# A change to a kernel

A Trainium2 kernel in raw Bass. Each change is traced through the code before it is run; then its result is given, and at the end why.

## The inputs

From the reference program:

~~~python
kernel_name = 'mk_adj_preln_d2_adj_r2_13f6dd'
~~~

The reference program's inputs, by name, type and shape:

~~~text
x: float32 [2048, 512]
adj: float32 [2048, 2048]
L0_gnn_adj_scaling_factor: float32 []
L0_gnn_weight: float32 [512, 512]
L0_gnn_wgt_alpha: float32 []
L0_gnn_act_alpha: float32 []
L0_gnn_act_alpha2: float32 []
~~~

## The kernel

This version passes the check below. Parts that the changes do not touch are left out, as marked.

~~~python
import numpy as np
import concourse.bass as bass
from concourse import mybir
from contextlib import ExitStack
P = 128
N = 2048
D = 512
T = N // P
KD = D // P
W = N // 2
B = W // P
UNITS = 2 * T
PAIR = 2 * N
RING = 6
EARLY = 6
ACT_LEVELS = 2 ** 4 - 1
WGT_LEVELS = 2 ** 3 - 1
SA = 256.0
SG = 256.0
SZ = 32.0
GROUPS = (0, 2, 6, 10, T)
LATE_GROUPS = (0, 13, 15, T)
MAGIC = 1.5 * 2.0 ** 23
EPS = 1e-5
ACT_COPIES = 4
def gnn_kernel(nc, x, adj, adj_scale, weight, wgt_alpha, act_alpha, act_alpha2, out):
    f32, f16 = mybir.dt.float32, mybir.dt.float16
    ALU, ACT = mybir.AluOpType, mybir.ActivationFunctionType
    ds = bass.ds
    ctx = ExitStack()
    with ctx:
        def sb(name, cols, dt=f32):
            return ctx.enter_context(nc.sbuf_tensor(name, [P, cols], dt))
        def pb(name, cols, dt=f32):
            return ctx.enter_context(nc.psum_tensor(name, [P, cols], dt))
        def sem(name):
            return ctx.enter_context(nc.semaphore(name))
        at = sb("at", T * PAIR, f16)
        feat = sb("feat", T * D)
        featp = feat[:, :].bitcast(f16)
        small = sb("small", T * D, f16)
        a_in = sb("a_in", 4 * W)
        zp = a_in[:, :].bitcast(f16)
        split = sb("split", 2 * 2 * W, f16)
        splitf = split[:, :].bitcast(f32)
        tmp = sb("tmp", 2 * D)
        junk = tmp[:, 0:D].bitcast(f16)
        ident = sb("ident", P, f16)
        ident32 = sb("ident32", P)
        mean_of = sb("mean_of", P)
        scal = sb("scal", 4)
        rec = sb("rec", 4)
        cst = sb("cst", 8)
# ... lines 54 to 62 left out
        nt2 = sb("nt2", 2 * T)
        rowsum = sb("rowsum", UNITS)
# ... lines 65 to 68 left out
        wstat = sb("wstat", 4)
        def late(tile, off, cols, dt):
            v = at[:, tile * PAIR + off:tile * PAIR + off + cols * (2 if dt == f32 else 1)]
            return v.bitcast(f32) if dt == f32 else v
        acc = late(15, 0, N, f32)
# ... lines 74 to 79 left out
        ps_a = pb("ps_a", 2 * D)
        ps_b = pb("ps_b", 2 * D)
        ps_p = pb("ps_p", 2 * D)
        ps_h = pb("ps_h", D)
        ps_m = pb("ps_m", D)
        BANK = [ps_a[:, 0:D], ps_a[:, D:2 * D], ps_b[:, 0:D], ps_b[:, D:2 * D], ps_h[:, :], ps_m[:, :],
                ps_p[:, 0:D], ps_p[:, D:2 * D]]
        def turn_bank(u):
            return ps_a if u < EARLY or u % 2 == 0 else ps_b
        def turn_before(u):
            return u if u <= EARLY else u - 1
        hT_ps_bank = [ps_h[:, :].bitcast(f16), ps_m[:, :].bitcast(f16)]
        def sup_bank(t):
            return ps_b[:, (t % 2) * D:(t % 2 + 1) * D]
        def l0_bank(r):
            return ps_p[:, (r % 2) * D:(r % 2 + 1) * D]
        scal_in = sem("scal_in")
        w_in = [sem("w_in0"), sem("w_in1")]
        x_in = [sem(f"x_in{n}") for n in range(T // 2)]
        a_arr = [sem(f"a_arr{k}") for k in range(RING)]
        s_arr = [sem(f"s_arr{k}") for k in range(4)]
        x1_stored = [sem(f"x1_stored{t}") for t in range(T)]
        x1_back = [sem(f"x1_back{k}") for k in range(4)]
        out_stored = sem("out_stored")
        consts = sem("consts")
        chain = sem("chain")
        magic_set = sem("magic_set")
# ... lines 107 to 121 left out
        sup_out = sem("sup_out")
        sup_clamped = sem("sup_clamped")
        sq_ready = sem("sq_ready")
        turned = sem("turned")
        rs_done = sem("rs_done")
        athi = sem("athi")
        atlo = sem("atlo")
        acc_done = sem("acc_done")
        col_ps = sem("col_ps")
        prod_done = sem("prod_done")
        x1_ready = sem("x1_ready")
        gt_ready = sem("gt_ready")
        ghi = sem("ghi")
        g_ready = sem("g_ready")
# ... lines 136 to 144 left out
        block = ctx.enter_context(nc.Block())
        x_tiles = x.rearrange("(t p) d -> p t d", p=P)
        out_tiles = out.rearrange("(t p) d -> p t d", p=P)
        feat3 = feat[:, :].rearrange("p (t d) -> p t d", d=D)
        at4 = at[:, :].rearrange("p (r two i) -> p r two i", two=2, i=N)
        def unit_in(u):
            k = u % RING
            return a_in[:, k * W:(k + 1) * W] if k < 4 else splitf[:, (k - 4) * W:(k - 3) * W]
        SLOT = (2, 3, 0, 1)
        def sum_in(v):
            k = SLOT[v % 4]
            return a_in[:, k * W:(k + 1) * W]
        def used(v):
            return v - v // T + 1
        def part(k, lo):
            return split[:, (2 * k + lo) * W:(2 * k + lo + 1) * W]
        def at_half(r, lo, h):
            return at[:, r * PAIR + lo * N + h * W:r * PAIR + lo * N + (h + 1) * W]
        def at_block(r, lo, j):
            return at[:, ds(r * PAIR + lo * N + j * P, P)]
        def at_across(h, lo, j):
            return at4[:, B * h:B * (h + 1), lo, j * P:(j + 1) * P]
        def g_part(t, lo):
            return featp[:, ds(t * 2 * D + lo * D, D)]
        def z_part(j, lo):
            if j < B:
                return small[:, (2 * j + lo) * D:(2 * j + lo + 1) * D]
            return zp[:, (2 * (j - B) + lo) * D:(2 * (j - B) + lo + 1) * D]
        def arrivals(u):
            return 16 * (u // RING + 1)
        @block.sync
        def _(sp):
            for h in range(2):
                sp.dma_start(w_raw[:, 2 * h * D:2 * (h + 1) * D].rearrange("p (k d) -> p k d", d=D),
                             weight.rearrange("(k p) d -> p k d", p=P)[:, 2 * h:2 * h + 2, :]).then_inc(w_in[h], 16)
            for n in range(T // 2):
                sp.dma_start(feat3[:, 2 * n:2 * n + 2, :], x_tiles[:, 2 * n:2 * n + 2, :]).then_inc(x_in[n], 16)
            def rows(u):
                sp.dma_start(unit_in(u), adj[(u // 2) * P:(u // 2 + 1) * P, (u % 2) * W:(u % 2 + 1) * W])\
                  .then_inc(a_arr[u % RING], 16)
            def rows_again(u):
                sp.wait_ge(turned, u - RING + 1)
                sp.wait_ge(rs_done, u - RING + 1)
                sp.wait_ge(acc_done, u - RING + 1)
                rows(u)
            def store_x1(t):
                sp.wait_ge(x1_ready, t + 1)
                sp.dma_start(out_tiles[:, t:t + 1, :], feat3[:, t:t + 1, :]).then_inc(x1_stored[t], 16)
            def sums(v):
                h, j = v // T, v % T
                sp.dma_start(sum_in(v), adj[j * P:(j + 1) * P, h * W:(h + 1) * W]).then_inc(s_arr[v % 4], 16)
            def first_sums(v, last_user):
                sp.wait_ge(turned, last_user + 1)
                sp.wait_ge(rs_done, last_user + 1)
                sp.wait_ge(acc_done, last_user + 1)
                sums(v)
            for u in range(RING):
                rows(u)
            for u in range(RING, 2 * RING):
                rows_again(u)
            for r in range(10):
                rows_again(2 * r + 2 * RING)
                rows_again(2 * r + 2 * RING + 1)
                store_x1(r)
            first_sums(0, 26)
            first_sums(1, 27)
            store_x1(10)
            store_x1(11)
            first_sums(2, 30)
            first_sums(3, 31)
            store_x1(12)
            for v in range(4, UNITS):
                if v in (4, 5, 6):
                    store_x1(v + 9)
                sp.wait_ge(slo, v - 3)
                sums(v)
            sp.wait_ge(z_ps, 2 * B)
            for k in range(4):
                for t in range(4 * k, 4 * k + 4):
                    sp.wait_ge(x1_stored[t], 16)
                sp.dma_start(feat3[:, 4 * k:4 * k + 4, :], out_tiles[:, 4 * k:4 * k + 4, :]).then_inc(x1_back[k], 16)
            for t in range(T):
                sp.wait_ge(y_out, t + 1)
                sp.dma_start(out_tiles[:, t:t + 1, :], feat3[:, t:t + 1, :]).then_inc(out_stored, 16)
            sp.wait_ge(out_stored, 16 * T)
        @block.gpsimd
        def _(pool):
            nc.gpsimd.memset(mean_of[:, :], 1.0 / P).then_inc(consts, 1)
            nc.gpsimd.memset(ident32[:, :], 0.0).then_inc(consts, 1)
            pool.wait_ge(consts, 2)
            nc.gpsimd.affine_select(out=ident32[:, :], in_=ident32[:, :], compare_op=ALU.not_equal, fill=1.0,
                                    base=0, pattern=[[-1, P]], channel_multiplier=1).then_inc(consts, 1)
            pool.wait_ge(consts, 3)
            nc.gpsimd.tensor_copy(ident[:, :], ident32[:, :]).then_inc(consts, 1)
            def rows_out(n):
                pool.wait_ge(xq_ready, n + 1)
                if n >= 2:
                    pool.wait_ge(hT_ps, n - 1)
                nc.gpsimd.tensor_scalar(hq[n % 2], xq[n % 2], -MAGIC, 1.0, ALU.add, ALU.mult).then_inc(hq_ready, 1)
            def support_out(m):
                pool.wait_ge(sup_clamped, m + 1)
                nc.gpsimd.tensor_scalar(small[:, 2 * m * D:2 * (m + 1) * D], sq[m % 2], -MAGIC, 1.0,
                                        ALU.add, ALU.mult).then_inc(sq_ready, 1)
            def accumulate(u):
                half = acc[:, (u % 2) * W:(u % 2 + 1) * W]
                pool.wait_ge(a_arr[u % RING], arrivals(u))
                if u < 2:
                    nc.gpsimd.tensor_scalar(half, unit_in(u), 0.0, 1.0, ALU.add, ALU.mult).then_inc(acc_done, 1)
                else:
                    pool.wait_ge(acc_done, u - 1)
                    nc.gpsimd.tensor_tensor(half, half, unit_in(u), ALU.add).then_inc(acc_done, 1)
            for n in range(T // 2):
                rows_out(n)
                if n >= 3:
                    support_out(n - 3)
            for m in range(T // 2 - 3, T // 2):
                support_out(m)
            for u in range(UNITS):
                accumulate(u)
        @block.scalar
        def _(act):
            for n, v in enumerate((adj_scale, wgt_alpha, act_alpha, act_alpha2)):
                act.dma_start(scal[:, n:n + 1], v.partition_broadcast(P)).then_inc(scal_in, 16)
            def root(n, a, b):
                act.wait_ge(var_ready, n)
                nc.scalar.activation(nt1[:, a:b], var[:, a:b], ACT.Sqrt).then_inc(sd_ready, 1)
            def row_sum(u):
                act.wait_ge(a_arr[u % RING], arrivals(u))
                if u:
                    act.wait_ge(rs_done, u)
                nc.scalar.activation(junk, unit_in(u), ACT.Copy, accum_out=rowsum[:, u:u + 1]).then_inc(rs_done, 1)
            def hi_turned(u):
                act.wait_ge(turned, u + 1)
                nc.scalar.activation(at_half(u // 2, 0, u % 2), turn_bank(u)[:, :], ACT.Copy, scale=SA)\
                  .then_inc(athi, 1)
            def normalise(n):
                if 2 * n in GROUPS:
                    act.wait_ge(shift_ready, GROUPS.index(2 * n) + 1)
                if n >= 2:
                    act.wait_ge(hq_ready, n - 1)
                for t in (2 * n, 2 * n + 1):
                    last = nc.scalar.activation(xq[n % 2][:, (t % 2) * D:(t % 2 + 1) * D], feat[:, t * D:(t + 1) * D],
                                                ACT.Relu, bias=shift[:, t:t + 1], scale=rd[:, t:t + 1])
                last.then_inc(xn_ready, 1)
            def copy_transposes(m):
                act.wait_ge(hT_ps, m + 1)
                if m >= 2:
                    act.wait_ge(sup_ps, 2 * (m - 1))
                nc.scalar.activation(hT[m % 2], hT_ps_bank[m % 2], ACT.Copy).then_inc(hT_ready, 1)
            def scale_support(m):
                for t in (2 * m, 2 * m + 1):
                    act.wait_ge(sup_ps, t + 1)
                    if m >= 2:
                        act.wait_ge(sq_ready, m - 1)
                    nc.scalar.activation(sq[m % 2][:, (t % 2) * D:(t % 2 + 1) * D], sup_bank(t), ACT.Identity,
                                         bias=pos_magic, scale=c_sup).then_inc(sup_out, 1)
            def group_root(g):
                root(g + 1, GROUPS[g] + (g > 0), GROUPS[g + 1] + 1)
            act.wait_ge(magic_set, 1)
            group_root(0)
            normalise(0)
            act.wait_ge(c_wgt_ready, 1)
            for h in range(2):
                half = w_raw[:, 2 * h * D:2 * (h + 1) * D]
                nc.scalar.activation(half, half, ACT.Identity, bias=b_wgt, scale=c_wgt).then_inc(w_scaled, 1)
                if h == 0:
                    group_root(1)
# ... lines 312 to 327 left out
            hi_turned(2)
            scale_support(3)
            normalise(6)
            hi_turned(3)
            scale_support(4)
            normalise(7)
            hi_turned(4)
            scale_support(5)
            hi_turned(5)
            scale_support(6)
            scale_support(7)
            for u in range(EARLY):
                row_sum(u)
            for u in range(EARLY, UNITS):
                row_sum(u)
                if u == UNITS - 2:
                    act.wait_ge(col_ps, 1)
                hi_turned(u)
            def late_root(g):
                root(5 + g, 0 if g == 0 else T + LATE_GROUPS[g], T + LATE_GROUPS[g + 1])
            def g_hi(t):
                act.wait_ge(x1_stored[t], 16)
                act.wait_ge(gt_ready, t + 1)
                nc.scalar.activation(g_part(t, 0), tmp[:, (t % 2) * D:(t % 2 + 1) * D], ACT.Relu).then_inc(ghi, 1)
            def sum_hi(v):
                act.wait_ge(sum_ready, v + 1)
                if v >= 2 and (v - 2) % T == T - 1:
                    act.wait_ge(z_ps, B * ((v - 2) // T + 1))
                elif v >= 2:
                    act.wait_ge(half_used, used(v - 2))
                nc.scalar.activation(part(v % 2, 0), sum_in(v), ACT.Copy).then_inc(shi, 1)
            def z_hi(t):
                act.wait_ge(z_ps, t + 1)
                nc.scalar.activation(z_part(t, 0), BANK[t % B], ACT.Copy, scale=cz[:, t:t + 1]).then_inc(zhi, 1)
            late_root(0)
            act.wait_ge(acc_done, UNITS)
            sum_hi(0)
            g_hi(0)
# ... lines 366 to 384 left out
        def _(dve):
            count = [0]
            def link(ins, fill=None):
                ins.then_inc(chain, 1)
                count[0] += 1
                if fill:
                    fill()
                dve.wait_ge(chain, count[0])
            def newton(n, a, b, fill=()):
                fill = list(fill) + [None] * (5 - len(fill))
                s = (lambda t: t[:, a:b])
                dve.wait_ge(sd_ready, n)
                link(nc.vector.reciprocal(s(inv), s(nt1)), fill[0])
                link(nc.vector.tensor_tensor(s(nt2), s(inv), s(inv), ALU.mult), fill[1])
                link(nc.vector.tensor_tensor(s(nt2), s(nt2), s(var), ALU.mult), fill[2])
                link(nc.vector.tensor_scalar(s(nt2), s(nt2), -0.5, 1.5, ALU.mult, ALU.add), fill[3])
                link(nc.vector.tensor_tensor(s(inv), s(inv), s(nt2), ALU.mult), fill[4])
            nc.vector.memset(pos_magic, MAGIC).then_inc(magic_set, 1)
            def stats(t):
                return st[:, 24 + 6 * (t % 4):30 + 6 * (t % 4)]
            def bn(t):
                if t % 2 == 0:
                    dve.wait_ge(x_in[t // 2], 16)
                return nc.vector.bn_stats(stats(t), feat[:, t * D:(t + 1) * D])
            def aggr(n, fill=None):
                for t in (2 * n, 2 * n + 1):
                    last = nc.vector.bn_aggr(mv[:, 2 * t:2 * t + 2], stats(t))
                link(last, fill)
            def group_var(a, b):
                nc.vector.tensor_scalar(var[:, a + 1:b + 1], mv3[:, a:b, 1], EPS, None, ALU.add).then_inc(var_ready, 1)
            def group_scale(n, a, b, fill=()):
                skip = 1 if a else 0
                newton(n, a + skip, b + 1, fill[:5])
                link(nc.vector.tensor_scalar(rd[:, a:b], inv[:, a + 1:b + 1], c_act, None, ALU.mult),
                     fill[5] if len(fill) > 5 else None)
                nc.vector.scalar_tensor_tensor(shift[:, a:b], mv3[:, a:b, 0], -1.0, rd[:, a:b],
                                               ALU.mult, ALU.mult).then_inc(shift_ready, 1)
            def quantise(n):
                dve.wait_ge(xn_ready, n + 1)
                nc.vector.tensor_scalar(xq[n % 2], xq[n % 2], float(ACT_LEVELS), MAGIC, ALU.min, ALU.add)\
                  .then_inc(xq_ready, 1)
            def copy_transposes(m):
                dve.wait_ge(hT_ps, m + 1)
                dve.wait_ge(sup_ps, 2 * (m - 1))
                nc.vector.tensor_copy(hT[m % 2], hT_ps_bank[m % 2]).then_inc(hT_moved, 1)
            def clip_support(m):
                dve.wait_ge(sup_out, 2 * m + 2)
                nc.vector.tensor_scalar(sq[m % 2], sq[m % 2], MAGIC, MAGIC + ACT_LEVELS, ALU.max, ALU.min)\
                  .then_inc(sup_clamped, 1)
            def round_weights(h):
                half = w_raw[:, 2 * h * D:2 * (h + 1) * D]
                dve.wait_ge(w_scaled, h + 1)
                return nc.vector.tensor_scalar(half, half, MAGIC, MAGIC + WGT_LEVELS, ALU.add, ALU.min)
            def weights_out(h):
                nc.vector.tensor_scalar(w_int[:, 2 * h * D:2 * (h + 1) * D], w_raw[:, 2 * h * D:2 * (h + 1) * D],
                                        MAGIC - WGT_LEVELS, -MAGIC, ALU.max, ALU.add).then_inc(w_ready, 1)
            def lo_turned(u):
                dve.wait_ge(athi, u + 1)
                nc.vector.scalar_tensor_tensor(at_half(u // 2, 1, u % 2), turn_bank(u)[:, :], SA,
                                               at_half(u // 2, 0, u % 2), ALU.mult, ALU.subtract).then_inc(atlo, 1)
# ... lines 445 to 450 left out
            bn(0)
            dve.wait_ge(wst_ready, 1)
            dve.wait_ge(wst_ps, 1)
            link(nc.vector.tensor_tensor(wstat[:, 2:3], wstat[:, 0:1], ps_m[:, 0:1], ALU.subtract))
            nc.vector.scalar_tensor_tensor(wstat[:, 3:4], wstat[:, 2:3], wstat[:, 2:3], wstat[:, 1:2],
                                           ALU.mult, ALU.add).then_inc(wst_ready, 1)
            link(bn(1))
            aggr(0)
            dve.wait_ge(wst_ps, 2)
            nc.vector.tensor_scalar(var[:, 0:1], ps_m[:, 1:2], float(D * D) / float(D * D - 1), None, ALU.mult)
            group_var(GROUPS[0], GROUPS[1])
            dve.wait_ge(scal_in, 64)
            link(nc.vector.reciprocal(rec[:, :], scal[:, :]), lambda: bn(2))
            def scales():
                nc.vector.tensor_scalar(c_act, rec[:, 2:3], float(ACT_LEVELS), None, ALU.mult)
                nc.vector.tensor_scalar(c_sup, scal[:, 2:3], scal[:, 1:2], 1.0 / WGT_LEVELS, ALU.mult, ALU.mult)
                nc.vector.tensor_scalar(c_out, rec[:, 0:1], scal[:, 0:1], scal[:, 3:4], ALU.mult, ALU.mult)
            def more_scales():
                nc.vector.tensor_scalar(c_sup, c_sup, rec[:, 3:4], None, ALU.mult)
                nc.vector.tensor_scalar(c_out, c_out, 1.0 / (ACT_LEVELS * SA), None, ALU.mult)
            def weights_scale():
                nc.vector.tensor_scalar(c_wgt, inv[:, 0:1], rec[:, 1:2], float(WGT_LEVELS), ALU.mult, ALU.mult)
            group_scale(1, GROUPS[0], GROUPS[1], [scales, None, more_scales, None, None, weights_scale])
            link(bn(3))
            nc.vector.tensor_scalar(b_wgt, ps_m[:, 0:1], c_wgt, -1.0, ALU.mult, ALU.mult).then_inc(c_wgt_ready, 1)
            aggr(1, lambda: bn(4))
            link(bn(5))
# ... lines 478 to 503 left out
            group_scale(4, GROUPS[3], GROUPS[4])
            lo_turned(1)
            for n in range(ACT_COPIES + 1, T // 2):
                clip_support(n - 3)
                quantise(n)
                copy_transposes(n - 1)
                lo_turned(n - 3)
            copy_transposes(T // 2 - 1)
            clip_support(5)
            lo_turned(5)
            clip_support(6)
            clip_support(7)
            def x1_tile(r):
                dve.wait_ge(prod_done, r + 1)
                xr = feat[:, r * D:(r + 1) * D]
                nc.vector.scalar_tensor_tensor(xr, l0_bank(r), c_out, xr, ALU.mult, ALU.add).then_inc(x1_ready, 1)
                dve.wait_ge(x1_ready, r + 1)
                link(nc.vector.bn_stats(stats(r), xr))
                nc.vector.bn_aggr(mv[:, 2 * r:2 * r + 2], stats(r))
            for r in range(12):
                lo_turned(2 * r + EARLY)
                x1_tile(r)
                lo_turned(2 * r + EARLY + 1)
            def late_var(g):
                a, b = LATE_GROUPS[g], LATE_GROUPS[g + 1]
                link(nc.vector.memset(pause[:, :], 0.0))
                nc.vector.tensor_scalar(var[:, T + a:T + b], mv3[:, a:b, 1], EPS, None, ALU.add).then_inc(var_ready, 1)
            def late_scale(g):
                a, b = LATE_GROUPS[g], LATE_GROUPS[g + 1]
                newton(5 + g, 0 if g == 0 else T + a, T + b)
                if g == 0:
                    link(nc.vector.tensor_tensor(inv[:, 0:T], inv[:, 0:T], mask[:, :], ALU.mult))
                    nc.vector.tensor_scalar(cz[:, :], inv[:, 0:T], 0.5 * SZ / (SA * SG), None, ALU.mult)
                link(nc.vector.scalar_tensor_tensor(rd[:, a:b], inv[:, T + a:T + b], SG, inv[:, a:b],
                                                    ALU.mult, ALU.mult))
            x1_tile(12)
            lo_turned(30)
            lo_turned(31)
            rs3 = rowsum[:, :].rearrange("p (t two) -> p t two", two=2)
            dve.wait_ge(rs_done, UNITS)
            dve.wait_ge(col_ps, 1)
            link(nc.vector.tensor_tensor(nt2[:, 0:T], rs3[:, :, 0], rs3[:, :, 1], ALU.add))
            link(nc.vector.tensor_scalar(nt2[:, 0:T], nt2[:, 0:T], 0.5, 1.0, ALU.mult, ALU.add))
            link(nc.vector.scalar_tensor_tensor(nt2[:, 0:T], ps_m[:, 0:T], 0.5 * P, nt2[:, 0:T],
                                                ALU.mult, ALU.add))
            link(nc.vector.tensor_scalar(mask[:, :], nt2[:, 0:T], 0.0, None, ALU.is_gt))
            nc.vector.tensor_scalar(var[:, 0:T], nt2[:, 0:T], 1e-30, None, ALU.max)
            late_var(0)
            late_scale(0)
            def g_tile(t):
                if t >= 2:
                    dve.wait_ge(g_ready, t - 1)
                nc.vector.tensor_scalar(tmp[:, (t % 2) * D:(t % 2 + 1) * D], feat[:, t * D:(t + 1) * D],
                                        mv3[:, t, 0:1], rd[:, t:t + 1], ALU.subtract, ALU.mult).then_inc(gt_ready, 1)
            def g_low(t):
                dve.wait_ge(ghi, t + 1)
                nc.vector.scalar_tensor_tensor(g_part(t, 1), tmp[:, (t % 2) * D:(t % 2 + 1) * D], 0.0, g_part(t, 0),
                                               ALU.max, ALU.subtract).then_inc(g_ready, 1)
            def sum_unit(v):
                h, j = v // T, v % T
                u = sum_in(v)
                u3 = u.rearrange("p (t i) -> p t i", i=P)
                dve.wait_ge(s_arr[v % 4], 16 * (v // 4 + 1))
                link(nc.vector.scalar_tensor_tensor(u3, u3, SA, at_across(h, 0, j), ALU.mult, ALU.add))
                last = nc.vector.tensor_tensor(u3, u3, at_across(h, 1, j), ALU.add)
                if j // B == h:
                    link(last)
                    diag = u[:, (j % B) * P:(j % B + 1) * P]
                    last = nc.vector.scalar_tensor_tensor(diag, ident[:, :], 2 * SA, diag, ALU.mult, ALU.add)
                last.then_inc(sum_ready, 1)
            def sum_lo(v):
                dve.wait_ge(shi, v + 1)
                nc.vector.tensor_tensor(part(v % 2, 1), sum_in(v), part(v % 2, 0), ALU.subtract).then_inc(slo, 1)
            def z_lo(t):
                dve.wait_ge(zhi, t + 1)
                nc.vector.scalar_tensor_tensor(z_part(t, 1), BANK[t % B], cz[:, t:t + 1], z_part(t, 0),
                                               ALU.mult, ALU.subtract).then_inc(z_ready, 1)
            sum_unit(0)
            g_tile(0)
            sum_lo(0)
            g_low(0)
            sum_unit(1)
            x1_tile(13)
            g_tile(1)
# ... lines 588 to 625 left out
            for t in range(T):
                dve.wait_ge(y_done, t + 1)
                dve.wait_ge(x1_back[t // 4], 16)
                xr = feat[:, t * D:(t + 1) * D]
                nc.vector.scalar_tensor_tensor(xr, BANK[t % 2], 1.0 / (SA * SZ), xr, ALU.mult, ALU.add)\
                  .then_inc(y_out, 1)
        @block.tensor
        def _(pe):
            pe.wait_ge(consts, 4)
            for n, col in enumerate((0, 3)):
                pe.wait_ge(wst_ready, n + 1)
                nc.tensor.matmul(ps_m[:, n:n + 1], mean_of[:, :], wstat[:, col:col + 1], start=True, stop=True)\
                  .then_inc(wst_ps, 1)
            def keep_warm(products):
                for _ in range(products):
                    nc.tensor.matmul(ps_p[:, D:D + P], mean_of[:, :], mean_of[:, :], start=True, stop=True)
            def wait_copied(m):
                if m < ACT_COPIES:
                    pe.wait_ge(hT_ready, m + 1)
                else:
                    pe.wait_ge(hT_moved, m - ACT_COPIES + 1)
            def support(m):
                wait_copied(m)
                for t in (2 * m, 2 * m + 1):
                    if t >= 2:
                        pe.wait_ge(sup_out, t - 1)
                    for k in range(KD):
                        last = nc.tensor.matmul(sup_bank(t), hT[m % 2][:, ((t % 2) * KD + k) * P:((t % 2) * KD + k + 1) * P],
                                                w_int[:, k * D:(k + 1) * D], start=(k == 0), stop=(k == KD - 1))
                    last.then_inc(sup_ps, 1)
            def transpose_rows(n):
                pe.wait_ge(hq_ready, n + 1)
                if n == 1:
                    pe.wait_ge(c_wgt_ready, 1)
                if n >= 2:
                    wait_copied(n - 2)
                for k in range(2 * KD):
                    last = nc.tensor.transpose(hT_ps_bank[n % 2][:, k * P:(k + 1) * P], hq[n % 2][:, k * P:(k + 1) * P],
                                               ident[:, :])
                last.then_inc(hT_ps, 1)
            def turn(u):
                pe.wait_ge(a_arr[u % RING], arrivals(u))
                if turn_before(u):
                    pe.wait_ge(atlo, turn_before(u))
                if u == EARLY + 1:
                    pe.wait_ge(sup_out, T)
                for k in range(B):
                    last = nc.tensor.transpose(turn_bank(u)[:, k * P:(k + 1) * P], unit_in(u)[:, k * P:(k + 1) * P],
                                               ident32[:, :])
                last.then_inc(turned, 1)
            def layer0(r, js):
                if js[0] == 0:
                    if r >= 2:
                        pe.wait_ge(x1_ready, r - 1)
                    pe.wait_ge(atlo, 2 * r + 2)
                for j in js:
                    if r == 0 and j % 2 == 0:
                        pe.wait_ge(sq_ready, j // 2 + 1)
                    for lo in range(2):
                        last = nc.tensor.matmul(l0_bank(r), at_block(r, lo, j), small[:, j * D:(j + 1) * D],
                                                start=(j == 0 and lo == 0), stop=(j == T - 1 and lo == 1))
                if js[-1] == T - 1:
                    last.then_inc(prod_done, 1)
            keep_warm(26)
            transpose_rows(0)
            keep_warm(8)
            pe.wait_ge(w_ready, 2)
            support(0)
            transpose_rows(1)
# ... lines 695 to 705 left out
            transpose_rows(4)
            support(4)
            turn(3)
            layer0(0, [0, 1])
            transpose_rows(5)
            support(5)
            turn(4)
            layer0(0, [2, 3])
            transpose_rows(6)
            support(6)
            turn(5)
            layer0(0, [4, 5])
            transpose_rows(7)
            support(7)
            layer0(0, [6, 7])
            layer0(0, [8, 9])
            layer0(0, [10, 11])
            layer0(0, [12, 13])
            layer0(0, [14, 15])
            turn(EARLY)
            layer0(1, list(range(B)))
            turn(EARLY + 1)
            layer0(1, list(range(B, T)))
            for r in range(2, 14):
                turn(2 * r + EARLY - 2)
                layer0(r, list(range(B)))
                turn(2 * r + EARLY - 1)
                if r == 13:
                    pe.wait_ge(acc_done, UNITS)
                    for k in range(T):
                        last = nc.tensor.matmul(ps_m[:, k:k + 1], acc[:, k * P:(k + 1) * P], mean_of[:, 0:1],
                                                start=True, stop=True)
                    last.then_inc(col_ps, 1)
                layer0(r, list(range(B, T)))
            layer0(14, list(range(T)))
            layer0(15, list(range(T)))
            def second(h, first, k, j, v):
                pe.wait_ge(slo, v + 1)
                if h == 0:
                    pe.wait_ge(g_ready, j + 1)
                for t in range(B):
                    if first:
                        if h == 0:
                            if t == 0:
                                pe.wait_ge(atlo, UNITS)
                            if t >= 6:
                                pe.wait_ge(x1_ready, t + 9)
                        else:
                            pe.wait_ge(z_ready, t + 1)
                    for lo, g_lo in ((0, 0), (0, 1), (1, 0)):
                        last = nc.tensor.matmul(BANK[t], part(k, lo)[:, t * P:(t + 1) * P], g_part(j, g_lo),
                                                start=(first and lo + g_lo == 0), stop=False)
                last.then_inc(half_used, 1)
            def second_last(h, k, j, v):
                pe.wait_ge(slo, v + 1)
                if h == 0:
                    pe.wait_ge(g_ready, j + 1)
                for t in range(B):
                    for lo, g_lo in ((0, 0), (0, 1), (1, 0)):
                        last = nc.tensor.matmul(BANK[t], part(k, lo)[:, t * P:(t + 1) * P], g_part(j, g_lo),
                                                start=False, stop=(lo == 1))
                    last.then_inc(z_ps, 1)
            def sweep(h):
                v = T * h
                second(h, True, 0, 0, v)
                second(h, False, 1, 1, v + 1)
                with pe.Fori(1, T // 2 - 1) as c:
                    for k in range(2):
                        second(h, False, k, 2 * c + k, v + 2 * c + k)
                second(h, False, 0, T - 2, v + T - 2)
                second_last(h, 1, T - 1, v + T - 1)
            sweep(0)
            sweep(1)
            def third(c, n, first):
                t = 2 * c + n
                if first:
                    pe.wait_ge(z_ready, B + n + 1)
                else:
                    pe.wait_ge(y_out, t - 1)
                for j in range(T):
                    if first and j >= B:
                        pe.wait_ge(z_ready, j + 1)
                    for lo, z_lo in ((0, 0), (0, 1), (1, 0)):
                        last = nc.tensor.matmul(BANK[n], at_block(t, lo, j), z_part(j, z_lo),
                                                start=(j == 0 and lo + z_lo == 0), stop=(j == T - 1 and lo == 1))
                last.then_inc(y_done, 1)
            third(0, 0, True)
            third(0, 1, True)
# ... lines 794 to 796 left out
_INS = ["x", "adj", "L0_gnn_adj_scaling_factor", "L0_gnn_weight", "L0_gnn_wgt_alpha", "L0_gnn_act_alpha",
        "L0_gnn_act_alpha2"]
def kernel(**inputs):
# ... lines 800 to 803 left out
    for name in _INS:
# ... lines 805 to 808 left out
        args.append(nc.dram_tensor(f"in_{name}", a.shape, mybir.dt.from_np(a.dtype), kind="ExternalInput").ap())
    args.append(nc.dram_tensor("out_0", (N, D), mybir.dt.float32, kind="ExternalOutput").ap())
# ... lines 811 to 814 left out
~~~

## The check

Each version is built for the chip and then run in the instruction-level simulator with its race detector on. The run must end, and the outputs must be finite and agree with the reference within bounds. A version can fail by a data race, a semaphore race, a deadlock, NaN or inf, wrong values, a read of memory that it has not written, or a refusal by the build. The simulator fills memory that was never written with NaN and refuses most reads of bytes that still belong to an earlier tile.

## Change 1, to the kernel above

~~~diff
--- before.py
+++ after.py
@@ -11,8 +11,10 @@
 B = W // P
 UNITS = 2 * T
 PAIR = 2 * N
-RING = 6
-EARLY = 6
+RING = 4
+EARLY = 4
+AHEAD = 8
+STAGES = 3
 ACT_LEVELS = 2 ** 4 - 1
 WGT_LEVELS = 2 ** 3 - 1
 SA = 256.0
@@ -42,9 +44,9 @@
         a_in = sb("a_in", 4 * W)
         zp = a_in[:, :].bitcast(f16)
         split = sb("split", 2 * 2 * W, f16)
-        splitf = split[:, :].bitcast(f32)
         tmp = sb("tmp", 2 * D)
-        junk = tmp[:, 0:D].bitcast(f16)
+        tmpp = tmp[:, :].bitcast(f16)
+        junk = split[:, 0:W]
         ident = sb("ident", P, f16)
         ident32 = sb("ident32", P)
         mean_of = sb("mean_of", P)
@@ -85,9 +87,7 @@
         BANK = [ps_a[:, 0:D], ps_a[:, D:2 * D], ps_b[:, 0:D], ps_b[:, D:2 * D], ps_h[:, :], ps_m[:, :],
                 ps_p[:, 0:D], ps_p[:, D:2 * D]]
         def turn_bank(u):
-            return ps_a if u < EARLY or u % 2 == 0 else ps_b
-        def turn_before(u):
-            return u if u <= EARLY else u - 1
+            return ps_a
         hT_ps_bank = [ps_h[:, :].bitcast(f16), ps_m[:, :].bitcast(f16)]
         def sup_bank(t):
             return ps_b[:, (t % 2) * D:(t % 2 + 1) * D]
@@ -97,6 +97,7 @@
         w_in = [sem("w_in0"), sem("w_in1")]
         x_in = [sem(f"x_in{n}") for n in range(T // 2)]
         a_arr = [sem(f"a_arr{k}") for k in range(RING)]
+        a_pre = [sem(f"a_pre{k}") for k in range(AHEAD - EARLY)]
         s_arr = [sem(f"s_arr{k}") for k in range(4)]
         x1_stored = [sem(f"x1_stored{t}") for t in range(T)]
         x1_back = [sem(f"x1_back{k}") for k in range(4)]
@@ -126,6 +127,9 @@
         rs_done = sem("rs_done")
         athi = sem("athi")
         atlo = sem("atlo")
+        hi_ready = sem("hi_ready")
+        lo_ready = sem("lo_ready")
+        at_moved = [[sem(f"at_moved{k}{lo}") for lo in range(2)] for k in range(STAGES)]
         acc_done = sem("acc_done")
         col_ps = sem("col_ps")
         prod_done = sem("prod_done")
@@ -148,8 +152,14 @@
         feat3 = feat[:, :].rearrange("p (t d) -> p t d", d=D)
         at4 = at[:, :].rearrange("p (r two i) -> p r two i", two=2, i=N)
         def unit_in(u):
-            k = u % RING
-            return a_in[:, k * W:(k + 1) * W] if k < 4 else splitf[:, (k - 4) * W:(k - 3) * W]
+            if EARLY <= u < AHEAD:
+                return late(9 - (u - EARLY) // 2, u % 2 * 2 * W, W, f32)
+            return a_in[:, (u % RING) * W:(u % RING + 1) * W]
+        def before(u):
+            return u - AHEAD if u < AHEAD + RING else u - RING
+        def stage(u, lo):
+            k = u % STAGES
+            return tmpp[:, lo * W:(lo + 1) * W] if k == 2 else split[:, (2 * k + lo) * W:(2 * k + lo + 1) * W]
         SLOT = (2, 3, 0, 1)
         def sum_in(v):
             k = SLOT[v % 4]
@@ -170,8 +180,17 @@
             if j < B:
                 return small[:, (2 * j + lo) * D:(2 * j + lo + 1) * D]
             return zp[:, (2 * (j - B) + lo) * D:(2 * (j - B) + lo + 1) * D]
-        def arrivals(u):
-            return 16 * (u // RING + 1)
+        def moved(u):
+            first = EARLY + (u - EARLY) % STAGES
+            return 16 * ((u - first) // STAGES + 1)
+        def wait_moved(engine, u):
+            for lo in range(2):
+                engine.wait_ge(at_moved[u % STAGES][lo], moved(u))
+        def wait_arrived(engine, u):
+            if EARLY <= u < AHEAD:
+                engine.wait_ge(a_pre[u - EARLY], 16)
+            else:
+                engine.wait_ge(a_arr[u % RING], 16 * (u // RING + 1 if u < EARLY else u // RING))
         @block.sync
         def _(sp):
             for h in range(2):
@@ -181,37 +200,42 @@
                 sp.dma_start(feat3[:, 2 * n:2 * n + 2, :], x_tiles[:, 2 * n:2 * n + 2, :]).then_inc(x_in[n], 16)
             def rows(u):
                 sp.dma_start(unit_in(u), adj[(u // 2) * P:(u // 2 + 1) * P, (u % 2) * W:(u % 2 + 1) * W])\
-                  .then_inc(a_arr[u % RING], 16)
+                  .then_inc(a_pre[u - EARLY] if EARLY <= u < AHEAD else a_arr[u % RING], 16)
             def rows_again(u):
-                sp.wait_ge(turned, u - RING + 1)
-                sp.wait_ge(rs_done, u - RING + 1)
-                sp.wait_ge(acc_done, u - RING + 1)
+                free_slot(before(u))
                 rows(u)
+            def free_slot(u):
+                if u < EARLY:
+                    sp.wait_ge(turned, u + 1)
+                    sp.wait_ge(rs_done, u + 1)
+                else:
+                    sp.wait_ge(hi_ready, u - EARLY + 1)
+                    sp.wait_ge(lo_ready, u - EARLY + 1)
+                sp.wait_ge(acc_done, u + 1)
+            def move(u):
+                if u == UNITS - 2:
+                    sp.wait_ge(col_ps, 1)
+                for lo, ready in ((0, hi_ready), (1, lo_ready)):
+                    sp.wait_ge(ready, u - EARLY + 1)
+                    sp.dma_start_transpose(at_half(u // 2, lo, u % 2).rearrange("p (b i) -> p b i", i=P), stage(u, lo))\
+                      .then_inc(at_moved[u % STAGES][lo], 16)
             def store_x1(t):
                 sp.wait_ge(x1_ready, t + 1)
                 sp.dma_start(out_tiles[:, t:t + 1, :], feat3[:, t:t + 1, :]).then_inc(x1_stored[t], 16)
             def sums(v):
                 h, j = v // T, v % T
                 sp.dma_start(sum_in(v), adj[j * P:(j + 1) * P, h * W:(h + 1) * W]).then_inc(s_arr[v % 4], 16)
-            def first_sums(v, last_user):
-                sp.wait_ge(turned, last_user + 1)
-                sp.wait_ge(rs_done, last_user + 1)
-                sp.wait_ge(acc_done, last_user + 1)
+            for u in range(AHEAD):
+                rows(u)
+            for u in range(EARLY, UNITS):
+                if u + RING < UNITS:
+                    rows_again(u + RING)
+                move(u)
+                if u % 2 and u >= 9:
+                    store_x1((u - 9) // 2)
+            for v, u in ((0, 30), (1, 31), (2, 28), (3, 29)):
+                free_slot(u)
                 sums(v)
-            for u in range(RING):
-                rows(u)
-            for u in range(RING, 2 * RING):
-                rows_again(u)
-            for r in range(10):
-                rows_again(2 * r + 2 * RING)
-                rows_again(2 * r + 2 * RING + 1)
-                store_x1(r)
-            first_sums(0, 26)
-            first_sums(1, 27)
-            store_x1(10)
-            store_x1(11)
-            first_sums(2, 30)
-            first_sums(3, 31)
             store_x1(12)
             for v in range(4, UNITS):
                 if v in (4, 5, 6):
@@ -247,7 +271,7 @@
                                         ALU.add, ALU.mult).then_inc(sq_ready, 1)
             def accumulate(u):
                 half = acc[:, (u % 2) * W:(u % 2 + 1) * W]
-                pool.wait_ge(a_arr[u % RING], arrivals(u))
+                wait_arrived(pool, u)
                 if u < 2:
                     nc.gpsimd.tensor_scalar(half, unit_in(u), 0.0, 1.0, ALU.add, ALU.mult).then_inc(acc_done, 1)
                 else:
@@ -269,10 +293,19 @@
                 act.wait_ge(var_ready, n)
                 nc.scalar.activation(nt1[:, a:b], var[:, a:b], ACT.Sqrt).then_inc(sd_ready, 1)
             def row_sum(u):
-                act.wait_ge(a_arr[u % RING], arrivals(u))
+                wait_arrived(act, u)
                 if u:
                     act.wait_ge(rs_done, u)
-                nc.scalar.activation(junk, unit_in(u), ACT.Copy, accum_out=rowsum[:, u:u + 1]).then_inc(rs_done, 1)
+                nc.scalar.activation(junk, unit_in(u), ACT.Copy, scale=SA, accum_out=rowsum[:, u:u + 1])\
+                  .then_inc(rs_done, 1)
+            def hi_rows(u):
+                wait_arrived(act, u)
+                if u >= EARLY + STAGES:
+                    wait_moved(act, u - STAGES)
+                if u == EARLY + 2:
+                    act.wait_ge(rs_done, EARLY)
+                nc.scalar.activation(stage(u, 0), unit_in(u), ACT.Copy, scale=SA, accum_out=rowsum[:, u:u + 1])\
+                  .then_inc(hi_ready, 1)
             def hi_turned(u):
                 act.wait_ge(turned, u + 1)
                 nc.scalar.activation(at_half(u // 2, 0, u % 2), turn_bank(u)[:, :], ACT.Copy, scale=SA)\
@@ -331,18 +364,15 @@
             hi_turned(3)
             scale_support(4)
             normalise(7)
-            hi_turned(4)
             scale_support(5)
-            hi_turned(5)
             scale_support(6)
             scale_support(7)
+            for u in range(EARLY, EARLY + 2):
+                hi_rows(u)
             for u in range(EARLY):
                 row_sum(u)
-            for u in range(EARLY, UNITS):
-                row_sum(u)
-                if u == UNITS - 2:
-                    act.wait_ge(col_ps, 1)
-                hi_turned(u)
+            for u in range(EARLY + 2, UNITS):
+                hi_rows(u)
             def late_root(g):
                 root(5 + g, 0 if g == 0 else T + LATE_GROUPS[g], T + LATE_GROUPS[g + 1])
             def g_hi(t):
@@ -351,6 +381,8 @@
                 nc.scalar.activation(g_part(t, 0), tmp[:, (t % 2) * D:(t % 2 + 1) * D], ACT.Relu).then_inc(ghi, 1)
             def sum_hi(v):
                 act.wait_ge(sum_ready, v + 1)
+                if v < 2:
+                    wait_moved(act, UNITS - 2 + v)
                 if v >= 2 and (v - 2) % T == T - 1:
                     act.wait_ge(z_ps, B * ((v - 2) // T + 1))
                 elif v >= 2:
@@ -507,12 +539,16 @@
                 clip_support(n - 3)
                 quantise(n)
                 copy_transposes(n - 1)
-                lo_turned(n - 3)
+                if n < 7:
+                    lo_turned(n - 3)
             copy_transposes(T // 2 - 1)
             clip_support(5)
-            lo_turned(5)
             clip_support(6)
             clip_support(7)
+            def lo_rows(u):
+                dve.wait_ge(hi_ready, u - EARLY + 1)
+                nc.vector.scalar_tensor_tensor(stage(u, 1), unit_in(u), SA, stage(u, 0), ALU.mult, ALU.subtract)\
+                  .then_inc(lo_ready, 1)
             def x1_tile(r):
                 dve.wait_ge(prod_done, r + 1)
                 xr = feat[:, r * D:(r + 1) * D]
@@ -520,10 +556,12 @@
                 dve.wait_ge(x1_ready, r + 1)
                 link(nc.vector.bn_stats(stats(r), xr))
                 nc.vector.bn_aggr(mv[:, 2 * r:2 * r + 2], stats(r))
+            for u in range(EARLY, AHEAD):
+                lo_rows(u)
             for r in range(12):
-                lo_turned(2 * r + EARLY)
+                lo_rows(2 * r + AHEAD)
                 x1_tile(r)
-                lo_turned(2 * r + EARLY + 1)
+                lo_rows(2 * r + AHEAD + 1)
             def late_var(g):
                 a, b = LATE_GROUPS[g], LATE_GROUPS[g + 1]
                 link(nc.vector.memset(pause[:, :], 0.0))
@@ -537,13 +575,11 @@
                 link(nc.vector.scalar_tensor_tensor(rd[:, a:b], inv[:, T + a:T + b], SG, inv[:, a:b],
                                                     ALU.mult, ALU.mult))
             x1_tile(12)
-            lo_turned(30)
-            lo_turned(31)
             rs3 = rowsum[:, :].rearrange("p (t two) -> p t two", two=2)
             dve.wait_ge(rs_done, UNITS)
             dve.wait_ge(col_ps, 1)
             link(nc.vector.tensor_tensor(nt2[:, 0:T], rs3[:, :, 0], rs3[:, :, 1], ALU.add))
-            link(nc.vector.tensor_scalar(nt2[:, 0:T], nt2[:, 0:T], 0.5, 1.0, ALU.mult, ALU.add))
+            link(nc.vector.tensor_scalar(nt2[:, 0:T], nt2[:, 0:T], 0.5 / SA, 1.0, ALU.mult, ALU.add))
             link(nc.vector.scalar_tensor_tensor(nt2[:, 0:T], ps_m[:, 0:T], 0.5 * P, nt2[:, 0:T],
                                                 ALU.mult, ALU.add))
             link(nc.vector.tensor_scalar(mask[:, :], nt2[:, 0:T], 0.0, None, ALU.is_gt))
@@ -578,6 +614,8 @@
                 dve.wait_ge(zhi, t + 1)
                 nc.vector.scalar_tensor_tensor(z_part(t, 1), BANK[t % B], cz[:, t:t + 1], z_part(t, 0),
                                                ALU.mult, ALU.subtract).then_inc(z_ready, 1)
+            for u in range(UNITS - STAGES, UNITS):
+                wait_moved(dve, u)
             sum_unit(0)
             g_tile(0)
             sum_lo(0)
@@ -664,11 +702,9 @@
                                                ident[:, :])
                 last.then_inc(hT_ps, 1)
             def turn(u):
-                pe.wait_ge(a_arr[u % RING], arrivals(u))
-                if turn_before(u):
-                    pe.wait_ge(atlo, turn_before(u))
-                if u == EARLY + 1:
-                    pe.wait_ge(sup_out, T)
+                wait_arrived(pe, u)
+                if u:
+                    pe.wait_ge(atlo, u)
                 for k in range(B):
                     last = nc.tensor.transpose(turn_bank(u)[:, k * P:(k + 1) * P], unit_in(u)[:, k * P:(k + 1) * P],
                                                ident32[:, :])
@@ -677,7 +713,11 @@
                 if js[0] == 0:
                     if r >= 2:
                         pe.wait_ge(x1_ready, r - 1)
-                    pe.wait_ge(atlo, 2 * r + 2)
+                    if r < EARLY // 2:
+                        pe.wait_ge(atlo, 2 * r + 2)
+                    else:
+                        wait_moved(pe, 2 * r)
+                        wait_moved(pe, 2 * r + 1)
                 for j in js:
                     if r == 0 and j % 2 == 0:
                         pe.wait_ge(sq_ready, j // 2 + 1)
@@ -709,11 +749,9 @@
             layer0(0, [0, 1])
             transpose_rows(5)
             support(5)
-            turn(4)
             layer0(0, [2, 3])
             transpose_rows(6)
             support(6)
-            turn(5)
             layer0(0, [4, 5])
             transpose_rows(7)
             support(7)
@@ -722,21 +760,14 @@
             layer0(0, [10, 11])
             layer0(0, [12, 13])
             layer0(0, [14, 15])
-            turn(EARLY)
-            layer0(1, list(range(B)))
-            turn(EARLY + 1)
-            layer0(1, list(range(B, T)))
-            for r in range(2, 14):
-                turn(2 * r + EARLY - 2)
-                layer0(r, list(range(B)))
-                turn(2 * r + EARLY - 1)
-                if r == 13:
-                    pe.wait_ge(acc_done, UNITS)
-                    for k in range(T):
-                        last = nc.tensor.matmul(ps_m[:, k:k + 1], acc[:, k * P:(k + 1) * P], mean_of[:, 0:1],
-                                                start=True, stop=True)
-                    last.then_inc(col_ps, 1)
-                layer0(r, list(range(B, T)))
+            for r in range(1, 13):
+                layer0(r, list(range(T)))
+            pe.wait_ge(acc_done, UNITS)
+            for k in range(T):
+                last = nc.tensor.matmul(ps_m[:, k:k + 1], acc[:, k * P:(k + 1) * P], mean_of[:, 0:1],
+                                        start=True, stop=True)
+            last.then_inc(col_ps, 1)
+            layer0(13, list(range(T)))
             layer0(14, list(range(T)))
             layer0(15, list(range(T)))
             def second(h, first, k, j, v):
@@ -746,8 +777,6 @@
                 for t in range(B):
                     if first:
                         if h == 0:
-                            if t == 0:
-                                pe.wait_ge(atlo, UNITS)
                             if t >= 6:
                                 pe.wait_ge(x1_ready, t + 9)
                         else:
~~~

### Trace

1. The diff, hunk by hunk.
- Constants: RING and EARLY go from 6 to 4; AHEAD = 8 and STAGES = 3 are new.
- Buffers: `splitf` goes, `tmpp` is an f16 view of `tmp`, `junk` becomes `split[:, 0:W]`.
- `turn_bank` is always `ps_a`; `turn_before` goes.
- Semaphores: new `a_pre[4]`, `hi_ready`, `lo_ready`, `at_moved[3][2]`.
- Helpers: `unit_in` puts units 4 to 7 in `at` tiles 9 and 8; `before`, `stage`, `moved`, `wait_moved`, `wait_arrived` are new.
- Sync: new `free_slot` and `move` (DMA transposes into `at`), reordered loop; `first_sums` goes.
- Pool: only the arrival wait changes.
- Scalar: `row_sum` takes scale SA; `hi_rows` writes a stage and `rowsum`; the late loop runs `hi_rows`; `sum_hi` waits on the moves.
- Vector: `lo_rows` replaces later `lo_turned`; `0.5` becomes `0.5 / SA`; waits on the last moves precede `sum_unit(0)`.
- Tensor: `turn` only for early units; `layer0` waits on moves for r >= 2; the column sums follow `layer0(12)`; the `atlo, UNITS` wait goes.

2. Prefetch space. Unit 4 goes to `late(9, 0, W, f32)`, 2048 f16 elements, and unit 5 to offset 2W = 2048; together they fill tile 9's PAIR = 4096. Units 6 and 7 fill tile 8. Whether the left-out views on `at` (lines 74 to 79) touch tiles 8 or 9 cannot be seen; `acc` is tile 15.
Who overwrites tile 9? `move(18)` does. It waits for `hi_ready` 15 and `lo_ready` 15, past both readers of units 4 and 5. Just before, `rows_again(22)` ran `free_slot(18)` with `acc_done` 19, so Pool is past them too. Ordered.

3. Arrival counts. Unit 0 is the first on `a_arr[0]`, value 16. Unit 8 waits for 16 * (8 // 4) = 32, the second DMA there, since unit 4 uses `a_pre[0]`. Unit 28 waits for 112, and `a_arr[0]` carries units 0, 8, 12, 16, 20, 24, 28: seven. Consistent.

4. Ring reuse. `before(8)` = 0, `before(11)` = 3, `before(12)` = 8. `free_slot(0)` needs `turned` 1, `rs_done` 1, `acc_done` 1; `free_slot(8)` needs `hi_ready` 5, `lo_ready` 5, `acc_done` 9. Hence `rs_done` is asked to reach only 4 by Sync, and later units use `hi_ready` in its place.

5. Stages. Unit 4 uses stage 1, unit 5 stage 2 (`tmpp`, 2 * D fp32 = 2W f16), unit 6 stage 0. `junk` aliases stage 0's high half; `hi_rows(6)` waits `rs_done, EARLY`, so the four junk writes are finished. `hi_rows(7)` waits for both moves of unit 4 (16 each). `lo_rows(7)` waits for `hi_ready` 4, so it is behind those moves as well.
Can one `at_moved` count mix two DMAs in flight? Unit 7's move needs `hi_ready` 4, which follows unit 4's full 16. The increments are ordered.

6. The transposes. Input `stage` is [128, 1024] f16 and the output is [128, 8, 128] in SBUF. The Trainium skill's DMA page asks for a 2-byte dtype, an SBUF destination, partitions in multiples of 16 and an HWDGE engine; all hold, with a single issuing stream (Sync). Element [p, b, i] receives unit[i, b*128 + p], the layout that PE transposes wrote. `at_half` starts at multiples of 2048 bytes. Nothing printed is refused.

7. Progress of the main loop. Sync at u = 4 waits in `rows_again(8)`; Scalar runs `hi_rows(4)`, `hi_rows(5)`, then `row_sum(0)`, which releases it. `move(4)` needs `lo_rows(4)`, which follows `clip_support(7)` and depends on no move.
Middle trip, r = 2: Vector runs `lo_rows(12)`, then `x1_tile(2)`, which needs moves 4 and 5, issued long before. Sync at u = 12 needs `free_slot(12)`, satisfied by `lo_rows(12)` and Pool's `acc_done` 13. `store_x1(0)` at u = 9 needs `x1_tile(0)`, which precedes `lo_rows(9)`.
Last: `move(30)` waits for `col_ps`, which PE sets after `layer0(12)` and `acc_done` 32; `layer0(12)` needs moves 24 and 25. No cycle, so Vector gets past `x1_tile(12)`.

8. PSUM after removed waits. `wait_ge(sup_out, T)` goes, but `layer0(0, [14, 15])` waits `sq_ready` 8, behind `sup_clamped` 8 and `sup_out` 16, so `ps_b` has been read. The `atlo, UNITS` wait goes; `layer0(1)` waits `atlo` 4, the last of Vector's four reads of `ps_a`, each behind Scalar's read by its `athi` wait. Both are closed by those lines.

9. The statistics wait on Vector. After `x1_tile(12)` the code keeps `dve.wait_ge(rs_done, UNITS)`, with UNITS = 32. Who increments `rs_done` now? The printed producer is `row_sum`, by its closing `.then_inc(rs_done, 1)`. Scalar calls it in `for u in range(EARLY): row_sum(u)`, four times. The loop that did `row_sum(u)` for the remaining units is now `hi_rows(u)`, ending in `.then_inc(hi_ready, 1)`.
So `rs_done` ends at 4, and 4 < 32.

10. Could a left-out line supply 28 more increments? Before the change, the printed loops called `row_sum` for range(6) and for range(6, 32): exactly 32, equal to the wait. `row_sum(u)` also waits `rs_done >= u`, so the count follows unit order. The diff adds no other increment, and the hunks leave the unseen lines as they were. Nothing fills the gap.

11. Consequence. Vector stops before `nt2`, `mask` and `late_var(0)`. `late_root(0)` on Scalar waits for `var_ready`, which only that code raises, so Scalar stops before `sum_hi(0)`. PE runs on through `layer0(13)`; `layer0(14)` passes with `x1_ready` 13, but `layer0(15)` needs `x1_ready` 14, from `x1_tile(13)`, later in Vector's program. Sync reaches `store_x1(13)` and stops as well. Every engine with work left depends on Vector.

12. Remaining places. `rowsum` holds SA times the sum, undone by `0.5 / SA`. `sum_hi(0)` and `sum_hi(1)` wait on units 30 and 31, stages 0 and 1, which are `part(0)` and `part(1)`. Vector waits on units 29 to 31 before `g_tile(0)` reuses `tmp`. The readers of `rowsum` would need `hi_ready` 28, and no line on Vector waits for that by name there, although `lo_rows(31)` waited for it earlier.

13. Weighing. The staging, the prefetch and the bank reuse close at their waits. The riskiest unseen point is the left-out `at` views against tiles 8 and 9, which is only possible. The wait for `rs_done` 32 with four increments fails on every schedule, and nothing printed fails earlier. The forecast is a hang.

Verdict before the run: it deadlocks (chance of passing: 3 in 100).

### Result

The version deadlocked.

~~~text
DeadlockException: Deadlock detected!
simulate(): machine quiescent with 6 timeline(s) still parked — deadlock:
  The program has branches, so an instruction said to be still to come may never run.
  Core 0: DVE is stuck at I-1324 (EventSemaphore, just before kernel.py:581): rs_done (Sem166) is 4 and must be >= 32. Everything found on this core that adds to it has run; ACT I-699 (Activation, kernel.py:299) is the last in program order.
  Core 0: PL is stuck at I-3661 (EventSemaphore, just after kernel.py:279): barrier_Pool_Activation_PE_DVE_SP_gather (Sem96) is 0 and must be >= 4. ACT I-3652 (Drain, just after kernel.py:393) would add 1, but comes 117 instructions after I-804, where ACT is stuck; 3 more instructions would add to it.
  Core 0: PE is stuck at I-2604 (EventSemaphore, just before kernel.py:725): x1_ready (Sem180) is 13 and must be >= 14. DVE I-1377 (TensorScalarPtr, kernel.py:555) would add 1, but comes 29 instructions after I-1324, where DVE is stuck; 2 more instructions would add to it.
  Core 0: SP is stuck at I-322 (DMACopy, kernel.py:224): x1_ready (Sem180) is 13 and must be >= 14. DVE I-1377 (TensorScalarPtr, kernel.py:555) would add 1, but comes 29 instructions after I-1324, where DVE is stuck; 2 more instructions would add to it.
  Core 0: ACT is stuck at I-804 (Activation, kernel.py:294): var_ready (Sem147) is 4 and must be >= 5. DVE I-1336 (TensorScalarPtr, kernel.py:568) would add 1, but comes 7 instructions after I-1324, where DVE is stuck; 2 more instructions would add to it.
~~~

## Trying a fix

Step 9 found this fault. DVE's message, rs_done 4 against 32, is its four row_sum increments against UNITS. The wait needs EARLY; rowsum's other 28 columns are covered by the hi_ready wait of 28 in lo_rows(31). The remaining stalls follow from DVE's.

~~~diff
--- before.py
+++ after.py
@@ -577,5 +577,5 @@
             x1_tile(12)
             rs3 = rowsum[:, :].rearrange("p (t two) -> p t two", two=2)
-            dve.wait_ge(rs_done, UNITS)
+            dve.wait_ge(rs_done, EARLY)
             dve.wait_ge(col_ps, 1)
             link(nc.vector.tensor_tensor(nt2[:, 0:T], rs3[:, :, 0], rs3[:, :, 1], ALU.add))
~~~

rs_done reaches exactly 4, and lo_rows(31) has already waited for hi_ready 28, so all 32 rowsum columns are ordered before the addition. Vector can then raise var_ready to 5 and x1_ready to 14. The code after this point has not run in this version: the first sums over stages 0 and 1, the reuse of tmp and the values of the DMA transposes could hide a second fault. Their printed waits close when recounted, so passing is likely. Chance of passing: 86 in 100.

The patched version passed the check.

The pass confirms that the wait for 32 on `rs_done`, against four increments, was the only fault the check had left to find. The patched version was not run on a chip. The patch cures the fault: `lo_rows(31)` already holds Vector until `hi_ready` is 28, so no order is lost. It gives up no overlap and no part of the change. The printed code shows no other wait on `rs_done` above 4.

## Why change 1 failed

The rule: a wait for at least a count can pass only if increments on that same semaphore can reach the count. It comes from the counts in the code and from the message. Before the change, `row_sum` ran for 6 and then 26 units, so the final wait for all units was met exactly.

A chip would hang too (not run): the Trainium skill's page on debugging hangs lists an unsatisfiable semaphore wait as a cause.

The trace in hindsight. Steps 9 and 10 decided it, and step 11 followed the stop to Scalar, PE and Sync.

Step 11 has one false clause: `var_ready`, "which only that code raises". `group_var` raises it too, and the message shows it already at 4; the fifth increment is `late_var(0)`'s.

Step 2 left open the unseen `at` views against tiles 8 and 9. The patched version keeps that placement, so the check found no fault there.

To carry over. When a change moves some iterations of a producer to a new function with a new semaphore, recount the old semaphore's increments against every wait that remains on it, above all a final wait on the full unit count.
